# A change to a kernel

A Trainium2 kernel in raw Bass. Each change is traced through the code before it is run; then its result is given, and at the end why.

## The inputs

From the reference program:

~~~python
kernel_name = 'mk_xattn_ffn_d4_seqx_r4_d018c2'
~~~

The reference program's inputs, by name, type and shape:

~~~text
x: float32 [8, 256, 256]
ctx_1024: float32 [8, 256, 256]
mask_BxS2_bk0: bool [8, 256]
mask_Bx1xSxS2_bf0: bool [8, 1, 256, 256]
L0_xattn_Wk: float32 [256, 256]
L0_xattn_Wq: float32 [256, 256]
L0_xattn_Wv: float32 [256, 256]
L0_xattn_Wo: float32 [256, 256]
L0_ffn_gate_w: float32 [256, 8]
L0_ffn_w1: float32 [8, 256, 1024]
L0_ffn_b1: float32 [8, 1024]
L0_ffn_w2: float32 [8, 1024, 256]
L0_ffn_b2: float32 [8, 256]
L1_xattn_ln_x_w: float32 [256]
L1_xattn_ln_x_b: float32 [256]
L1_xattn_ln_l_w: float32 [256]
L1_xattn_ln_l_b: float32 [256]
L1_xattn_Wq: float32 [256, 512]
L1_xattn_Wkv: float32 [256, 1024]
L1_xattn_q_scale: float32 [64]
L1_xattn_k_scale: float32 [64]
L1_xattn_Wo: float32 [512, 256]
L1_xattn_ln_o_w: float32 [256]
L1_xattn_ln_o_b: float32 [256]
L1_ffn_W_in: float32 [256, 1024]
L1_ffn_b_in: float32 [1024]
L1_ffn_W_out: float32 [1024, 256]
L1_ffn_b_out: float32 [256]
L2_xattn_ln_media_w: float32 [256]
L2_xattn_ln_media_b: float32 [256]
L2_xattn_ln_lat_w: float32 [256]
L2_xattn_ln_lat_b: float32 [256]
L2_xattn_Wq: float32 [256, 512]
L2_xattn_Wk: float32 [256, 512]
L2_xattn_Wv: float32 [256, 512]
L2_xattn_Wout: float32 [512, 256]
L2_ffn_Wg: float32 [256, 8]
L2_ffn_bg: float32 [8]
L2_ffn_W1: float32 [8, 256, 512]
L2_ffn_b1: float32 [8, 512]
L2_ffn_W2: float32 [8, 512, 256]
L2_ffn_b2: float32 [8, 256]
L3_xattn_wq_w: float32 [256, 256]
L3_xattn_wq_b: float32 [256]
L3_xattn_wk_w: float32 [256, 256]
L3_xattn_wk_b: float32 [256]
L3_xattn_wv_w: float32 [256, 256]
L3_xattn_wv_b: float32 [256]
L3_xattn_wo_w: float32 [256, 256]
L3_xattn_wo_b: float32 [256]
L3_xattn_ln_g: float32 [256]
L3_xattn_ln_b: float32 [256]
L3_ffn_w1: float32 [1024, 256]
L3_ffn_b1: float32 [1024]
L3_ffn_w2: float32 [256, 1024]
L3_ffn_b2: float32 [256]
~~~

## The kernel

This version passes the check below. Parts that the changes do not touch are left out, as marked.

~~~python
import numpy as np
import concourse.bass as bass
import concourse.mybir as mybir
from contextlib import ExitStack
ACT = mybir.ActivationFunctionType
ALU = mybir.AluOpType
AX = mybir.AxisListType
F32 = mybir.dt.float32
F32R = mybir.dt.float32r
BF16 = mybir.dt.bfloat16
U8 = mybir.dt.uint8
I32 = mybir.dt.int32
# ... lines 13 to 33 left out
    def __init__(self, sem, step=1, base=0):
        self.sem, self.step, self.base = sem, step, base
    def after(self, n):
        return Flag(self.sem, self.step, self.base + n * self.step)
class Seat:
    def __init__(self, e, sem):
        self.e, self.sem, self.n, self.met = e, sem, 0, {}
    def wait_ge(self, flag, n):
        value = flag.base + n * flag.step
        if n > 0 and self.met.get(id(flag.sem), 0) < value:
            self.e.wait_ge(flag.sem, value)
            self.met[id(flag.sem)] = value
# ... lines 46 to 49 left out
    def settle(self, n=None):
        n = self.n if n is None else n
# ... lines 52 to 61 left out
    def bank(self, k):
        return self.banks[self.at[k] % len(self.banks)]
# ... lines 64 to 66 left out
def region(base, own=F32):
    state = [0]
    def take(words, dt=own, **dims):
# ... lines 70 to 72 left out
        if dt is not own:
# ... lines 74 to 84 left out
class Core:
    def __init__(self, nc, io, out, ctx):
# ... lines 87 to 99 left out
        self.ident = sb("ident", [128, 128])
# ... lines 101 to 123 left out
    def arena(self, name, words, dt=F32):
        if self.scope is None:
# ... lines 126 to 140 left out
        o, _ = COLS[name]
# ... lines 142 to 145 left out
    def bank(self, i):
        return self.banks[i][:, :]
    def stats(self, v, dst, src, t, flag=None):
        v.chain(v.e.bn_stats(self.st[:, t % 8, :], src))
        ins = v.e.bn_aggr(dst, self.st[:, t % 8, :])
        if flag is not None:
# ... lines 152 to 155 left out
    def residual(self, v, t, src, heir, flag=None):
        if flag is None:
            v.chain(v.e.tensor_tensor(self.X[:, t, :], src, self.X[:, t, :], ALU.add))
        else:
            v.e.tensor_tensor(self.X[:, t, :], src, self.X[:, t, :], ALU.add).then_inc(flag[0].sem, 1)
            v.wait_ge(*flag)
        if heir:
            self.stats(v, self.mv[:, t, :], self.X[:, t, :], t, self.stat_of[heir] if t % 4 == 3 else None)
# ... lines 164 to 170 left out
            if n != name:
                seat.wait_ge(f, 1)
    def pass_(self, seat, name):
        self.raise_(seat, name)
        self.meet(seat, name)
class Norm:
    def __init__(self, k, tag, slots, affine=None, twice=False, fresh=False, hook=None):
        self.k, self.slots, self.affine, self.twice, self.fresh, self.hook = k, slots, affine, twice, fresh, hook
        self.source = None
        self.stat = k.flag("n_stat", 4)
        self.rsd = k.flag("n_rs", 4)
        self.tok = k.flag("n_tok", 4)
        self.tr = k.flag("n_tr", 8)
        self.ha = k.flag("n_ha", 4)
        self.hd = k.flag("n_hd", 4)
        k.stat_of[tag] = self.stat
    def keep(self, t):
        return self.slots[t % len(self.slots)]
    def order(self):
        for i in range(6):
            for what, g in (("stat", i), ("norm", i - 1), ("turn", i - 2)):
                if 0 <= g < 4:
                    yield what, g
    def pe(self, t, behind=None):
        k = self.k
        for g in range(4):
            for c in k.setup.between(g) if self.fresh else ():
                k.setup.group_pe(t, c)
            t.wait_ge(self.tok, g + 1)
            for c in range(2):
                b = k.banks[(2 * g + c) % 4]
                if g >= 2:
                    t.wait_ge(self.ha if c == 0 else self.hd, g - 1)
                for j in range(4):
                    ins = t.e.transpose(b[:, j * 128:(j + 1) * 128], self.keep(4 * g + j)[:, c * 128:(c + 1) * 128], k.ident[:, :])
                ins.then_inc(self.tr.sem, 1)
            if behind and g:
                behind(g - 1)
        if behind:
            behind(3)
    def dv(self, v, amid=None):
        k = self.k
        for what, g in self.order():
            T = range(4 * g, 4 * g + 4)
# ... lines 215 to 221 stand in the diff
                v.chain(ins)
# ... lines 223 to 228 stand in the diff
                    v.wait_ge(self.tr, 2 * (g - len(self.slots) // 4) + 2)
                    if self.hook:
                        v.settle()
                for t in T:
                    ins = v.e.tensor_scalar(self.keep(t), k.X[:, t, :], k.mv[:, t, 0:1], k.rs[:, t:t + 1], ALU.subtract, ALU.mult)
                ins.then_inc(self.tok.sem, 1)
                if amid and g == 0:
                    amid()
            elif what == "turn":
                if self.hook:
                    v.wait_ge(self.tok, g + 1)
                    for t in T:
                        self.hook(v, t, self.keep(t))
                v.wait_ge(self.tr, 2 * g + 2)
                o, i = k.HT[:, 1, g * 512:(g + 1) * 512], k.bank((2 * g + 1) % 4)
                if self.affine:
                    w, b = self.affine
                    ins = v.e.tensor_scalar(o, i, k.col(w, 1), k.col(b, 1), ALU.mult, ALU.add)
                else:
                    ins = v.e.tensor_copy(o, i)
                ins.then_inc(self.hd.sem, 1)
    def ac(self, a):
        k = self.k
        for g in range(4):
            for c in k.setup.between(g) if self.fresh else ():
                k.setup.group_ac(a, c)
            a.wait_ge(self.tr, 2 * g + 1)
            o, i = k.HT[:, 0, g * 512:(g + 1) * 512], k.bank((2 * g) % 4)
            if self.affine:
                w, b = self.affine
                ins = a.e.activation(o, i, ACT.Identity, scale=k.col(w, 0), bias=k.col(b, 0))
            else:
                ins = a.e.activation(o, i, ACT.Copy)
            ins.then_inc(self.ha.sem, 1)
    def po(self, g):
        k, eps = self.k, 1e-5
        for j in range(4):
            dst, var = k.rs[:, 4 * j:4 * j + 4], k.mv[:, 4 * j:4 * j + 4, 1]
            g.wait_ge(self.stat, j + 1)
            if self.twice:
                g.chain(g.e.tensor_scalar(dst, var, 1.0 + eps, eps * eps, ALU.mult, ALU.add))
            else:
                g.chain(g.e.tensor_scalar(dst, var, eps, None, ALU.add))
            g.e.tensor_tensor(dst, dst, k.nhalf[:, 0:4], ALU.pow).then_inc(self.rsd.sem, 1)
# ... lines 273 to 275 left out
class Setup:
    def __init__(self, k):
        self.k = k
        self.idn, self.cst, self.causal = k.dma("b2", 1), k.dma("cst", 4), k.dma("mk", 1)
# ... lines 280 to 290 left out
        k.setup = self
    def sp(self, s):
        k, io = self.k, self.k.io
        s.e.dma_start(k.ident[:, :], io["consts"][:, 0:128]).then_inc(self.idn.sem, 16)
# ... lines 295 to 317 left out
        g.wait_ge(self.cst_, 1)
        k.rstd(g, k.crs[:, :], k.cmv[:, :, 1], 16, self.crs)
    def dv(self, v):
        k = self.k
        v.e.memset(k.onesbb[:, :], 1.0)
        v.e.memset(k.onesf[:, :], 1.0)
        v.e.memset(k.nhalf[:, :], -0.5).then_inc(self.made.sem, 1)
    def group_dv(self, v, g):
        v.wait_ge(self.tr, 2 * g + 2)
        v.e.tensor_copy(self.k.ctxT[:, 1, g * 512:(g + 1) * 512], self.k.bank(4 + (2 * g + 1) % 4)).then_inc(self.cd.sem, 1)
    def stats_dv(self, v, i):
        k, T = self.k, (2 * i, 2 * i + 1)
        if i < 8:
            for t in T:
                ins = v.e.bn_stats(k.st[:, t % 8, :], self.ctx0[:, t, :])
            v.chain(ins)
            for t in T:
                ins = v.e.bn_aggr(k.cmv[:, t, :], k.st[:, t % 8, :])
            if i < 7:
                v.chain(ins)
            else:
                ins.then_inc(self.cst_.sem, 1)
        elif i == 8:
            v.wait_ge(self.cst, 4)
            v.e.tensor_copy(k.ids[:, :, :], k.small[:, 640:672].rearrange("p (c t) -> p c t", c=2))
            v.e.tensor_copy(k.identb[:, :], k.ident[:, :])
            v.e.tensor_scalar(k.rev[:, :], k.iota[:, 0:8], -1.0, 8.0, ALU.mult, ALU.add)
    def ac(self, a):
        c = self.k.io["ctx"].rearrange("(t p) d -> p t d", p=128)
        for g in range(4):
            a.e.dma_start(self.ctx0[:, 4 * g:4 * g + 4, :], c[:, 4 * g:4 * g + 4, :]).then_inc(self.ctx[g].sem, 16)
    def group_ac(self, a, g):
        a.wait_ge(self.tr, 2 * g + 1)
        a.e.activation(self.k.ctxT[:, 0, g * 512:(g + 1) * 512], self.k.bank(4 + (2 * g) % 4), ACT.Copy).then_inc(self.ca.sem, 1)
    def pe(self, t):
        t.wait_ge(self.idn, 1)
    def group_pe(self, t, g):
        k = self.k
        t.wait_ge(self.ctx[g], 1)
        for c in range(2):
            b = k.bank(4 + (2 * g + c) % 4)
            if g >= 2:
                t.wait_ge(self.ca if c == 0 else self.cd, g - 1)
            for j in range(4):
# ... lines 362 to 368 stand in the diff
        self.k = k
        r = region(k.arena("l0", 14720))
        rb = region(k.WB)
        self.On, self.OnT = rb(512, a=2, n=256), rb(512, j=2, n=256)
        rb(3072)
        self.norm = Norm(k, "l0", tiles(rb(2048, t=8, d=256)), fresh=True)
        self.K = [r(512, c=2, n=256) for _ in range(2)]
        self.Q = [[r(512, c=2, n=256) for _ in range(2)] for _ in range(2)]
        self.V = [r(1024, t=2, h=16, d=32) for _ in range(2)]
        self.P = [r(512) for _ in range(8)]
        self.PT = [r(512) for _ in range(4)]
        self.O = [rb(1024, q=4, n=256) for _ in range(2)]
        self.causal = k.small[:, 0:512].rearrange("p (a n) -> p a n", a=2)
        self.mx, self.rc = k.small[:, 512:528], [k.small[:, 528 + 16 * i:544 + 16 * i] for i in range(2)]
        f = k.flag
        self.scored, self.maxed, self.exped, self.turned = f("scored", 128), f("maxed", 128), f("exped", 128), f("turned", 128)
        self.pt, self.ptd, self.pved, self.oev = f("pt", 96), f("l0_ptd", 32), f("pved", 32), f("oev", 16)
        self.km, self.qm, self.vm = f("keys", 8), f("queries", 8), f("p_vmm", 8)
        self.kd, self.qa, self.qd, self.va = f("lo", 8), f("hi", 8), f("p_cxn", 8), f("p_val", 8)
        self.ott, self.onrm, self.ont, self.ona = f("ztr", 16), f("p_nrm", 16), f("p_cxt", 8), f("p_cxe", 8)
        self.opd, self.ores = f("outp", 8), f("res", 8)
        self.vzero = f("l0_vzero", 1)
        self.first = [("K", 0, 0), ("Q", 0, 0), ("V", 0, 0)]
        self.last = [("ot", 7, 0), ("ot", 7, 1), ("on", 7, 0), ("out", 7, 0)]
        self.steps = [self.step(n) for n in range(self.QUADS + 2)]
        takes = list(self.first)
        for n, (a, b) in enumerate(self.steps):
            own = [("unit", 4 * (n - 1) + x, 0) for x in range(4)] if 0 <= n - 1 < self.QUADS else []
            takes += own[0:2] + a + own[2:4] + b
        self.T = Turns((5, 6, 7), takes + self.last)
        k.leave()
    def step(self, n):
        b, q = divmod(n, 4)
        a, z = [], []
        if b < 7:
            a += {0: [("K", b + 1, 0)], 1: [("Q", b + 1, 0)], 3: [("V", b + 1, 0)]}.get(q, [])
        if q >= 2 and 1 <= b:
            z += [("ot", b - 1, 0), ("ot", b - 1, 1)] if q == 2 else [("on", b - 1, 0)]
        if q == 1 and b >= 2:
            z += [("out", b - 2, 0)]
        return a, z
    def free(self, t, key):
        was = self.T.before(key)
        if was is None:
# ... lines 413 to 436 left out
    def pe_piece(self, t, kind, b, j):
        k, u = self.k, self.k.setup
        bk = k.bank(self.T.bank((kind, b, j)))
# ... lines 440 to 456 left out
        elif kind == "ot":
            t.wait_ge(self.oev, 2 * b + 2)
            for q in range(4):
                ins = t.e.transpose(bk[:, q * 128:(q + 1) * 128], self.O[b % 2][:, q, j * 128:(j + 1) * 128], k.ident[:, :])
            ins.then_inc(self.ott.sem, 1)
        elif kind == "on":
            t.wait_ge(self.onrm, 2 * b + 2)
            for i in range(2):
                for a in range(2):
                    ins = t.e.transpose(bk[:, i * 256 + a * 128:i * 256 + (a + 1) * 128], self.On[:, a, i * 128:(i + 1) * 128], k.ident[:, :])
# ... lines 467 to 473 left out
    def pe(self, t):
# ... lines 475 to 477 left out
        t.wait_ge(k.setup.ca, 4)
        t.wait_ge(k.setup.cd, 4)
        for p in self.first:
            self.pe_piece(t, *p)
        for n, (mid, end) in enumerate(self.steps):
# ... lines 483 to 486 left out
            for x in range(4):
# ... lines 488 to 491 left out
                if 0 <= u < 4 * self.QUADS:
# ... lines 493 to 495 left out
                    for j in range(4):
                        o = 2 * (j % 2) + j // 2
                        ins = t.e.transpose(T[:, o * 128:(o + 1) * 128], self.P[u % 8][:, j * 128:(j + 1) * 128], k.ident[:, :])
# ... lines 499 to 505 left out
        b, c, o, _ = self.heads(n)
# ... lines 507 to 517 left out
        b, _, _, heads = self.heads(n)
# ... lines 519 to 534 left out
        bk = k.bank(self.T.bank((kind, b, j)))
# ... lines 536 to 549 left out
    def ac(self, a):
        k = self.k
        self.norm.ac(a)
        a.wait_ge(k.setup.cst, 4)
# ... lines 554 to 582 left out
    def dv_piece(self, v, kind, b, j):
        k = self.k
        bk = k.bank(self.T.bank((kind, b, j)))
# ... lines 586 to 601 left out
        elif kind == "out":
            v.wait_ge(self.opd, b + 1)
            k.residual(v, 2 * b, bk[:, 0:256], "e0")
            k.residual(v, 2 * b + 1, bk[:, 256:512], "e0", (self.ores, b + 1))
    def dv(self, v):
# ... lines 607 to 612 left out
        v.wait_ge(k.setup.cst, 4)
        v.wait_ge(k.setup.causal, 1)
# ... lines 615 to 617 left out
        for n, (mid, end) in enumerate(self.steps):
# ... lines 619 to 628 left out
            for p in mid:
                self.dv_piece(v, *p)
            u = 4 * (n - 1) + 2
            if 0 <= u < 4 * self.QUADS:
                self.turn_out(v, u)
                v.e.tensor_copy(self.PT[2], k.bank(self.T.bank(("unit", u, 0)))).then_inc(self.ptd.sem, 1)
            for p in end:
                self.dv_piece(v, *p)
            k.setup.stats_dv(v, n)
        for p in self.last:
            self.dv_piece(v, *p)
    def po(self, g):
        self.norm.po(g)
        self.k.setup.factors(g)
    def sp(self, s):
        pass
class Experts:
    SHIFTED, SELECTED, PLACED, KNOWN, GATED = 1, 2, 3, 4, 5
    def __init__(self, k, tag, heir, ff, topk, nt, temp, bias, nwb):
        self.k, self.tag, self.heir, self.ff, self.topk, self.nt, self.temp, self.bias, self.nwb = \
            k, tag, heir, ff, topk, nt, temp, bias, nwb
        n = self.n = 16 * topk
        nf = self.nf = ff // 128
        self.nw = 4 * ff + nf
        A = k.arena(tag + "a", 14880)
        r = region(A[:, 0:6656] if topk == 2 else A[:, 0:10752])
        self.Hn = A[:, 10752:14880].rearrange("p (t d) -> p t d", t=16)
        self.norm = Norm(k, tag, tiles(self.Hn[:, :, 0:256]))
        self.w = [k.WB[:, i * 4104:(i + 1) * 4104] for i in range(2)] + [r(4104)] if ff == 1024 else \
            [k.WB[:, i * 2052:(i + 1) * 2052] for i in range(4)]
        self.gb = [r(ff, f=nf, n=128) for _ in range(2)]
        self.gw = k.gates[:, 0 if tag == "e0" else 1, :].rearrange("p (k n) -> p k n", k=2)
        self.L, self.G, self.E = (r(128, t=16, e=8) for _ in range(3))
        self.M = r(128 * topk, c=topk, t=16, e=8)
        self.S = r(128 * topk, c=topk, t=16, e=8)
        self.gv = k.small[:, 672:672 + 16 * topk].rearrange("p (c t) -> p c t", c=topk)
        self.m1, self.d = r(16), r(16)
        self.selb = r(64 * topk, dt=BF16)
        self.I = [r(8 * n, t=n, e=8) for _ in range(2)]
        self.nb = [r(8) for _ in range(3)]
        self.pos, self.ex = r(n, dt=I32), r(nt, dt=I32)
        self.posf, self.cmpb, self.exf = r(n), r(8 * nt, i=nt, e=8), r(nt)
        self.b2 = r(256)
        self.xs = [r(258) for _ in range(3)]
# ... lines 673 to 679 stand in the diff
        self.Y = [A[:, o:o + 4096].rearrange("p (t d) -> p t d", t=16) for o in (10752, 6656)[0:topk]]
        self.beside = ()
        self.cleared = (k.setup.z0, 3) if tag == "e0" else (k.setup.z2, 5)
        self.a_b2 = k.dma("b2", 1)
        self.ax = [k.dma(f"ex{i}", len(range(i, nt, 3))) for i in range(3)]
        self.aw = [k.dma(f"ew{i}", len(range(i, nt, nwb))) for i in range(nwb)]
        self.ay = [k.dma(f"ey{i}", len(range(i, nt, 3))) for i in range(3)]
        self.sc = k.dma("scatter", n)
        self.ag = [k.dma(f"gather{i}", 1) for i in range(4 * topk)]
        f = k.flag
# ... lines 690 to 697 stand in the diff
        k.leave()
    def pe(self, t):
        k, nf = self.k, self.nf
        self.fence.pass_(t, "pe")
        self.norm.pe(t, lambda g: self.logits_pe(t, g))
        for other in self.beside:
            other.first_pe(t)
        bk, n = k.bank(7), self.n
        t.wait_ge(self.routing, self.SELECTED)
        t.e.matmul(bk[:, 0:8 * n], k.trib[:, :], self.selb, start=True, stop=True)
# ... lines 708 to 732 stand in the diff
        for i in range(self.nt):
            if i + 1 < self.nt:
                self.up_pe(t, i + 1)
# ... lines 736 to 749 stand in the diff
        self.norm.ready(t, 4 * g)
        for i in range(4 * g, 4 * g + 4):
            for c in range(2):
                ins = t.e.matmul(bk[:, i * 8:(i + 1) * 8], k.HT[:, c, i * 128:(i + 1) * 128], self.gw[:, c, :], start=c == 0, stop=c == 1)
        if g == 3:
            ins.then_inc(self.logits.sem, 1)
    def turn_pe(self, t, i):
        k, x = self.k, self.xs[i % 3]
# ... lines 758 to 765 stand in the diff
            ins = t.e.transpose(T[:, c * 128:(c + 1) * 128], x[:, c * 128:(c + 1) * 128], k.ident[:, :])
        ins.then_inc(self.xt_t.sem, 1)
    def up_pe(self, t, i):
        k, ff, nq = self.k, self.ff, self.nq
        w = self.w[i % self.nwb]
        t.wait_ge(self.aw[i % self.nwb], i // self.nwb + 1)
        t.wait_ge(self.xt_d, i + 1)
        for q in range(nq):
            at = i * nq + q
            bk = k.bank(at % 4)
            t.wait_ge(self.gel, 4 * (at - 3))
            for j in range(4):
                ft = 4 * q + j
                for c in range(2):
                    ins = t.e.matmul(bk[:, j * 128:(j + 1) * 128], w[:, c * ff + ft * 128:c * ff + ft * 128 + 128],
                                     self.xT[i % 2][:, c, :], start=c == 0, stop=c == 1)
            ins.then_inc(self.up_q.sem, 1)
    def ac(self, a):
        k, nf, nq = self.k, self.nf, self.nq
        self.fence.pass_(a, "ac")
        self.norm.ac(a)
# ... lines 787 to 793 stand in the diff
            for q in range(nq):
                at = i * nq + q
                a.wait_ge(self.up_q, at + 1)
                for j in range(4):
                    ft = 4 * q + j
                    a.e.activation(g[:, ft, :], k.bank(at % 4)[:, j * 128:(j + 1) * 128], ACT.Gelu,
                                   bias=w[:, 4 * self.ff + ft:4 * self.ff + ft + 1]).then_inc(self.gel.sem, 1)
    def over(self, x):
        return x.rearrange("p (t o) -> p t o", o=1).to_broadcast([128, 16, 8])
    def select(self, v):
        k, e, L, E, M, S = self.k, v.e, self.L, self.E, self.M, self.S
        topk, m1, bc = self.topk, self.m1, self.over
        revb = k.rev[:, :].rearrange("p (o e) -> p o e", o=1).to_broadcast([128, 16, 8])
        v.wait_ge(self.logits, 1)
        lg = k.bank(7)[:, 0:128].rearrange("p (t e) -> p t e", e=8)
        if self.bias is not None:
            v.chain(e.tensor_tensor(L, lg, self.bias.rearrange("p (o e) -> p o e", o=1).to_broadcast([128, 16, 8]), ALU.add))
            v.chain(e.tensor_scalar(L, L, 1.0 / self.temp, None, ALU.mult))
        else:
            v.chain(e.tensor_copy(L, lg))
        v.chain(e.tensor_reduce(m1, L, AX.X, ALU.max))
        e.tensor_tensor(E, L, bc(m1), ALU.subtract).then_inc(self.routing.sem, 1)
        for c in range(topk):
            if c:
                v.chain(e.tensor_scalar(S[:, 0, :, :], M[:, c - 1, :, :], -3.0e38, None, ALU.mult))
                v.chain(e.tensor_tensor(L, L, S[:, 0, :, :], ALU.add))
                v.chain(e.tensor_reduce(m1, L, AX.X, ALU.max))
            v.chain(e.tensor_tensor(M[:, c, :, :], L, bc(m1), ALU.is_equal))
            v.chain(e.tensor_tensor(M[:, c, :, :], M[:, c, :, :], revb, ALU.mult))
            v.chain(e.tensor_reduce(m1, M[:, c, :, :], AX.X, ALU.max))
            v.chain(e.tensor_tensor(M[:, c, :, :], M[:, c, :, :], bc(m1), ALU.is_equal))
    def worth(self, v):
        e, G, E, M, S = v.e, self.G, self.E, self.M, self.S
        topk, d, gv, bc = self.topk, self.d, self.gv, self.over
        v.wait_ge(self.exped, 1)
        v.chain(e.tensor_reduce(d, E, AX.X, ALU.add))
        v.chain(e.reciprocal(d, d))
        v.chain(e.tensor_tensor(E, E, bc(d), ALU.mult))
        for c in range(topk):
            v.chain(e.tensor_tensor(S[:, c, :, :], E, M[:, c, :, :], ALU.mult))
            v.chain(e.tensor_reduce(gv[:, c, :], S[:, c, :, :], AX.X, ALU.add))
        if topk == 2:
            v.chain(e.tensor_tensor(d, gv[:, 0, :], gv[:, 1, :], ALU.add))
            v.chain(e.tensor_scalar(d, d, 1e-9, None, ALU.add))
# ... lines 838 to 841 left out
            e.tensor_tensor(G, S[:, 0, :, :], bc(d), ALU.mult).then_inc(self.routing.sem, 1)
        else:
            e.tensor_copy(G, S[:, 0, :, :]).then_inc(self.routing.sem, 1)
    def route(self, v):
        k, e, n, nt, I, nb = self.k, v.e, self.n, self.nt, self.I, self.nb
        Mf = self.M.rearrange("p c t e -> p (c t) e")
        e.tensor_copy(self.selb, Mf.rearrange("p t e -> p (t e)")).then_inc(self.routing.sem, 1)
        v.wait_ge(self.counted, 1)
        bk = k.bank(7)
        pre = bk[:, 0:8 * n].rearrange("p (t e) -> p t e", e=8)
        tot = bk[:, 256:256 + 8 * n].rearrange("p (t e) -> p t e", e=8)
        v.chain(e.tensor_copy(I[0], tot))
        cur, s = 0, 1
        while s < n:
            o, i = I[1 - cur], I[cur]
            e.tensor_tensor(o[:, s:n, :], i[:, s:n, :], i[:, 0:n - s, :], ALU.add)
            v.chain(e.tensor_copy(o[:, 0:s, :], i[:, 0:s, :]))
            cur, s = 1 - cur, s * 2
        inc, exc = I[cur], I[1 - cur]
        v.chain(e.tensor_tensor(exc, inc, tot, ALU.subtract))
        v.chain(e.tensor_tensor(exc, exc, pre, ALU.add))
        v.chain(e.tensor_scalar(nb[0], inc[:, n - 1, :], 63.5, 1.0 / 128, ALU.add, ALU.mult))
        v.chain(e.tensor_scalar(nb[0], nb[0], MAGIC, MAGIC, ALU.add, ALU.subtract))
        v.chain(e.tensor_copy(nb[1], nb[0]))
        cur, s = 1, 1
        while s < 8:
            o, i = nb[3 - cur], nb[cur]
            e.tensor_tensor(o[:, s:8], i[:, s:8], i[:, 0:8 - s], ALU.add)
            v.chain(e.tensor_copy(o[:, 0:s], i[:, 0:s]))
            cur, s = 3 - cur, s * 2
        T = nb[cur]
        v.chain(e.tensor_tensor(nb[0], T, nb[0], ALU.subtract))
        v.chain(e.tensor_scalar(nb[0], nb[0], 128.0, None, ALU.mult))
        v.chain(e.tensor_tensor(exc, exc, nb[0].rearrange("p (o e) -> p o e", o=1).to_broadcast([128, n, 8]), ALU.add))
        v.chain(e.tensor_tensor(exc, exc, Mf, ALU.mult))
        v.chain(e.tensor_reduce(self.posf, exc, AX.X, ALU.add))
        e.tensor_copy(self.pos, self.posf).then_inc(self.routing.sem, 1)
        v.chain(e.tensor_tensor(self.cmpb[0:1, :, :], T[0:1, :].rearrange("p (o e) -> p o e", o=1).to_broadcast([1, nt, 8]),
                                k.iota[0:1, 0:nt].rearrange("p (i o) -> p i o", o=1).to_broadcast([1, nt, 8]), ALU.is_le))
        v.chain(e.tensor_reduce(self.exf[0:1, :], self.cmpb[0:1, :, :], AX.X, ALU.add))
        e.tensor_scalar(self.ex[0:1, :], self.exf[0:1, :], 7.0, None, ALU.min).then_inc(self.routing.sem, 1)
    def dv(self, v):
        k, nf, nt, topk = self.k, self.nf, self.nt, self.topk
        self.fence.pass_(v, "dv")
        self.norm.dv(v)
        self.select(v)
        self.route(v)
# ... lines 889 to 909 stand in the diff
            if i + 2 < nt:
# ... lines 911 to 916 stand in the diff
    def finish(self, v, g):
        k, topk, T = self.k, self.topk, range(4 * g, 4 * g + 4)
        for c in range(topk):
            v.wait_ge(self.ag[topk * g + c], 1)
            for t in T:
                ins = v.e.scalar_tensor_tensor(out=k.X[:, t, :], in0=self.Y[c][:, t, :], scalar=self.gv[:, c, t:t + 1], in1=k.X[:, t, :],
                                               op0=ALU.mult, op1=ALU.add)
            v.chain(ins)
        for t in T:
            ins = v.e.bn_stats(k.st[:, t % 8, :], k.X[:, t, :])
        v.chain(ins)
        for t in T:
            ins = v.e.bn_aggr(k.mv[:, t, :], k.st[:, t % 8, :])
        ins.then_inc(k.stat_of[self.heir].sem, 1)
    def turn_dv(self, v, i):
        k = self.k
        v.wait_ge(self.xt_t, i + 1)
# ... lines 934 to 939 stand in the diff
        k, n = self.k, self.n
        self.fence.pass_(g, "po")
        self.norm.po(g)
        g.wait_ge(self.routing, self.PLACED)
        g.wait_ge(*self.cleared)
        g.wait_ge(self.norm.tok, 4)
        for c in range(self.topk):
            g.wait_ge(self.sc, 16 * c)
            g.chain(g.e.tensor_copy(self.Hn[:, :, 256:258].bitcast(I32),
                                    k.ids[:, c, :].rearrange("p (t o) -> p t o", o=1).to_broadcast([128, 16, 2])))
            for t in range(16):
                g.e.indirect_dma_start(out=self.h, out_offset=bass.IndirectOffsetOnAxis(ap=self.pos[:, c * 16 + t:c * 16 + t + 1], axis=0),
                                       in_=self.Hn[:, t, :], in_offset=None).then_inc(self.sc.sem, 16)
        for i in range(self.nt):
            g.wait_ge(self.yc, i + 1)
            g.e.indirect_dma_start(out=self.y, out_offset=bass.IndirectOffsetOnAxis(ap=self.place[:, i:i + 1], axis=0),
                                   in_=self.ys[i % 3], in_offset=None).then_inc(self.ay[i % 3].sem, 16)
    def load_w(self, s, i):
        w = self.w[i % self.nwb]
        s.wait_ge(self.routing, self.KNOWN)
        s.wait_ge(self.dn, i - self.nwb + 1)
        x = s.e.value_load(self.ex[0:1, i:i + 1], min_val=0, max_val=7)
        s.e.dma_start(w[:, 0:self.nw].rearrange("p (o n) -> p o n", o=1),
                      self.pack[bass.ds(x, 1), :, :].rearrange("o p n -> p o n")).then_inc(self.aw[i % self.nwb].sem, 16)
    def load_x(self, s, i):
        s.wait_ge(self.sc, self.n)
        s.wait_ge(self.xt_t, i - 2)
        s.wait_ge(self.xt_d, i - 2)
        s.e.dma_start(self.xs[i % 3], self.h[i * 128:(i + 1) * 128, :]).then_inc(self.ax[i % 3].sem, 16)
    def sp(self, s):
        self.fence.meet(s, "sp")
        s.e.dma_start(self.b2[0:8, :], self.b2d).then_inc(self.a_b2.sem, 16)
        for other in self.beside:
            other.ahead_sp(s)
        for i in range(self.nwb):
            self.load_w(s, i)
        for i in range(5):
            self.load_x(s, i)
        for i in range(self.nt):
            if i + 5 < self.nt:
                self.load_x(s, i + 5)
            if i + self.nwb < self.nt:
                self.load_w(s, i + self.nwb)
    def sp_finish(self, s):
# ... lines 984 to 990 left out
class Perceiver:
    N = 128
    def __init__(self, k, which, heir, affine_x, affine_z):
        self.k, self.which, self.heir, self.affine_x = k, which, heir, affine_x
# ... lines 995 to 1072 left out
    def free_m(self, t, key):
        was = self.M.before(key)
        if was is None:
# ... lines 1076 to 1085 left out
    def free_z(self, seat, key):
        was = self.Z.before(key)
        if was is None:
# ... lines 1089 to 1101 left out
    def pe_piece(self, t, kind, g, j, s):
        k, key = self.k, (kind, g, j)
        if kind == "context":
            if s == 1:
# ... lines 1106 to 1108 left out
                for c in range(2):
                    for i in range(2):
                        ins = t.e.transpose(bk[:, (2 * c + i) * 128:(2 * c + i + 1) * 128], self.xn[:, i, c * 128:(c + 1) * 128], k.ident[:, :])
# ... lines 1112 to 1142 left out
        elif s == 3:
            z, T, e = self.kn[self.Z.bank(key)], k.bank(5), 3 * g + j
            was = self.U.before(key)
            if was is not None:
                t.wait_ge(self.made, 3 * was[1] + was[2] + 1)
            t.wait_ge(self.nrm, e + 1)
            for c in range(2):
                for i in range(2):
                    ins = t.e.transpose(T[:, (2 * c + i) * 128:(2 * c + i + 1) * 128], z[:, i * 256 + c * 128:i * 256 + (c + 1) * 128], k.ident[:, :])
            ins.then_inc(self.zt.sem, 1)
    def pe(self, t):
# ... lines 1154 to 1161 left out
        for i in range(0, self.N + 4, 2):
# ... lines 1163 to 1165 left out
            for x in range(2):
# ... lines 1167 to 1170 left out
                if 0 <= u < self.N:
# ... lines 1172 to 1174 left out
                    for j in range(4):
                        ins = t.e.transpose(T[:, j * 128:(j + 1) * 128], self.P[u % 4][:, j * 128:(j + 1) * 128], k.ident[:, :])
# ... lines 1177 to 1270 left out
    def dv_piece(self, v, kind, g, j, s):
        k, key = self.k, (kind, g, j)
        if kind == "context":
            if s == 0:
                v.wait_ge(self.ax, g + 1)
                v.wait_ge(k.setup.crs, 1)
# ... lines 1277 to 1280 left out
        elif kind == "out":
            if self.which == 2:
                if s == 2:
                    bk = k.bank(self.M.bank(key))
                    v.wait_ge(self.opm, g + 1)
                    k.residual(v, 2 * g, bk[:, 0:256], self.heir)
                    k.residual(v, 2 * g + 1, bk[:, 256:512], self.heir, (self.opx, g + 1))
# ... lines 1288 to 1303 left out
            elif s == 5:
                y = self.kn[self.Z.bank(key)]
                v.wait_ge(self.oa, g + 1)
                k.residual(v, 2 * g, y[:, 0:256], self.heir)
                k.residual(v, 2 * g + 1, y[:, 256:512], self.heir, (self.opx, g + 1))
# ... lines 1309 to 1401 left out
    def po(self, q):
        self.fence.pass_(q, "po")
        if self.which == 1:
            q.wait_ge(self.k.setup.rows, 1)
# ... lines 1406 to 1429 left out
class Beside:
# ... lines 1431 to 1436 left out
    def amid_pe(self, t, n):
        pass
    def amid_dv(self, v, n):
        pass
# ... lines 1441 to 1446 left out
class Layer1Ffn(Beside):
# ... lines 1448 to 1461 left out
        self.hq, self.up, self.gel, self.hidq = f("f1_hq", 4), f("up", 32), f("gel", 32), f("f1_hidq", 4)
# ... lines 1463 to 1469 left out
    def pe(self, t):
# ... lines 1471 to 1473 left out
        for c in range(2):
            for q in range(2):
# ... lines 1476 to 1478 left out
                for j in range(4):
                    ins = t.e.transpose(bk[:, j * 128:(j + 1) * 128], self.WI[:, 4 * q + j, c * 128:(c + 1) * 128], k.ident[:, :])
# ... lines 1481 to 1503 left out
    def spread_pe(self, t, dst, nth):
# ... lines 1505 to 1507 left out
        t.e.transpose(b[0:1, 0:128], dst, k.ident[:, :]).then_inc(self.amt.sem, 1)
# ... lines 1509 to 1538 left out
    def dv(self, v):
# ... lines 1540 to 1563 left out
        for n in range(4):
# ... lines 1565 to 1569 left out
            for j in range(4):
# ... lines 1571 to 1573 left out
                k.residual(v, t, k.bank(4 + t % 3)[:, 0:256], self.heir, (self.res, t + 1))
# ... lines 1575 to 1591 left out
class Layer3Attention(Beside):
# ... lines 1593 to 1596 left out
        self.norm = Norm(k, "x3", tiles(self.Hn))
        self.a_m = k.dma("mask0", 1)
        self.pen = k.small[:, 0:16]
        self.Cs = [r(512, a=2, n=256) for _ in range(2)]
        self.Qs = [r(512, a=2, n=256) for _ in range(3)]
        self.As = [k.ctxT[:, 0, b * 256:(b + 1) * 256] for b in range(8)]
        self.ys = [r(256) for _ in range(6)]
        f = k.flag
        self.km, self.vm, self.qm = f("keys", 8), f("x3_vm", 8), f("queries", 8)
        self.kb, self.vb, self.qb = f("x3_kb", 8), f("x3_vb", 8), f("x3_qb", 8)
        self.am, self.ad, self.cm, self.ca = f("x3_am", 8), f("x3_ad", 8), f("x3_cm", 8), f("x3_ca", 8)
        self.om, self.od, self.st, self.rn = f("outp", 8), f("x3_od", 8), f("ost", 8), f("orn", 8)
        self.yn, self.ya, self.res = f("oy", 8), f("oa", 8), f("res", 8)
        self.penned = f("x3_pen", 1)
        self.fence = Fence(k)
        walk = []
        for i in range(10):
            for what, b in (("Q", i), ("C", i - 1), ("O", i - 2)):
                if 0 <= b < 8:
                    walk.append((what, b))
        self.R = Turns((4, 5, 6, 7, 0, 1, 2, 3), walk)
        k.leave()
    def places(self, free):
        r = region(free.rearrange("p t d -> p (t d)"))
        self.Ks, self.Vs = ([r(512, a=2, n=256) for _ in range(2)] for _ in range(2))
        self.mk = r(1024, dt=U8, t=16, n=256)
    def weights(self, W, ready):
        (self.wq, self.wk, self.wv, self.wo), self.ready_w = W, ready
    def free(self, t, key):
        was = self.R.before(key)
        if was is not None:
            what, b = was
            t.wait_ge({"Q": self.qb, "C": self.ca, "O": self.od}[what], b + 1)
    def keys_pe(self, t, b):
        k, lo = self.k, b * 256
        t.wait_ge(*self.ready_w)
        for h, w, flag, was in ((0, self.wk, self.km, self.kb), (1, self.wv, self.vm, self.vb)):
            bk = k.bank(2 * (b % 2) + h)
            t.wait_ge(was, b - 1)
            for a in range(2):
                for c in range(2):
                    ins = t.e.matmul(bk[:, a * 256:(a + 1) * 256], k.ctxT[:, c, lo + a * 128:lo + (a + 1) * 128], w[:, c, :],
                                     start=c == 0, stop=c == 1)
            ins.then_inc(flag.sem, 1)
    def first_pe(self, t):
# ... lines 1642 to 1648 stand in the diff
            t.wait_ge(self.kb, b + 1)
            t.wait_ge(self.vb, b + 1)
            for c in range(2):
                for a in range(2):
                    ins = t.e.matmul(k.bank(6)[:, c * 128:(c + 1) * 128], K[:, a, c * 128:(c + 1) * 128], V[:, a, c * 128:(c + 1) * 128],
                                     start=a == 0, stop=a == 1)
            ins.then_inc(self.am.sem, 1)
        if b + 2 < 8:
            self.keys_pe(t, b + 2)
        if b == 8:
            t.wait_ge(self.ad, 8)
    def keys_dv(self, v, b):
        k = self.k
        for h, dst, bias, done, flag in ((0, self.Ks, "bk", self.km, self.kb), (1, self.Vs, "bv", self.vm, self.vb)):
            v.wait_ge(done, b + 1)
            v.wait_ge(self.am, b - 1)
            bk = k.bank(2 * (b % 2) + h)
            v.e.tensor_tensor(dst[b % 2], bk.rearrange("p (a n) -> p a n", a=2),
                              k.row(bias).rearrange("p (o n) -> p o n", o=1).to_broadcast([128, 2, 256]), ALU.add).then_inc(flag.sem, 1)
    def first_dv(self, v):
# ... lines 1669 to 1675 stand in the diff
                              k.blk[:, :].rearrange("p (o n) -> p o n", o=1).to_broadcast([128, 2, 128]), ALU.mult).then_inc(self.ad.sem, 1)
        if b + 2 < 8:
            self.keys_dv(v, b + 2)
    def step_dv(self, v, i):
        if i == 0:
            v.wait_ge(self.a_m, 1)
            v.mark(v.e.tensor_reduce(self.pen, self.mk, AX.X, ALU.max))
        elif i == 1:
            v.settle()
            v.e.tensor_scalar(self.pen, self.pen, -3.0e38, 3.0e38, ALU.mult, ALU.mult).then_inc(self.penned.sem, 1)
    def pe(self, t):
        k = self.k
        self.fence.pass_(t, "pe")
        self.norm.pe(t)
        t.wait_ge(*self.ready_w)
        for i in range(10):
            if i == 2:
                self.norm.ready(t, 15)
            if i < 8:
                lo = i * 256
                bk = k.bank(self.R.bank(("Q", i)))
                self.free(t, ("Q", i))
                self.norm.ready(t, 2 * i)
                for c in range(2):
                    for d in range(2):
                        ins = t.e.matmul(bk[:, c * 256:(c + 1) * 256], self.wq[:, d, c * 128:(c + 1) * 128], k.HT[:, d, lo:lo + 256],
                                         start=d == 0, stop=d == 1)
                ins.then_inc(self.qm.sem, 1)
            b = i - 1
            if 0 <= b < 8:
                bk = k.bank(self.R.bank(("C", b)))
                self.free(t, ("C", b))
                t.wait_ge(self.ad, b + 1)
                t.wait_ge(self.qb, b + 1)
                for c in range(2):
                    ins = t.e.matmul(bk[:, c * 256:(c + 1) * 256], self.As[b][:, c * 128:(c + 1) * 128], self.Qs[b % 3][:, c, :],
                                     start=True, stop=True)
                ins.then_inc(self.cm.sem, 1)
            b = i - 2
            if 0 <= b < 8:
                bk = k.bank(self.R.bank(("O", b)))
                self.free(t, ("O", b))
                t.wait_ge(self.ca, b + 1)
                for a in range(2):
# ... lines 1720 to 1740 left out
    def dv(self, v):
# ... lines 1742 to 1744 left out
        for i in range(10):
# ... lines 1746 to 1775 left out
            if 0 <= b < 8:
                y = self.rows_of(b)
                v.wait_ge(self.ya, b + 1)
                k.residual(v, 2 * b, y[0], self.heir)
                k.residual(v, 2 * b + 1, y[1], self.heir, (self.res, b + 1))
    def rows_of(self, b):
        return [self.ys[2 * b % 6 + a] for a in range(2)]
    def po(self, g):
# ... lines 1784 to 1786 left out
        for i in range(9):
# ... lines 1788 to 1794 left out
            for y in self.rows_of(b):
                g.chain(g.e.tensor_tensor(y, y, k.row("lng"), ALU.mult))
                ins = g.e.tensor_tensor(y, y, k.row("lnb"), ALU.add)
                if y is self.rows_of(b)[0]:
# ... lines 1799 to 1802 left out
class Layer3Ffn(Beside):
# ... lines 1804 to 1826 left out
        self.xn, self.up, self.hd, self.gel = f("f3_xn", n), f("up", n), f("f3_h", n), f("gel", n)
# ... lines 1828 to 1836 left out
        self.T = Turns((4, 5), takes)
# ... lines 1838 to 1879 left out
    def pe(self, t):
        k = self.k
        self.fence.pass_(t, "pe")
        for i, s in self.walk():
            if s in (8, 20):
# ... lines 1885 to 1888 left out
                if was is not None:
# ... lines 1890 to 2012 left out
        self.k, self.base, self.after, self.loads = k, region(base), after, []
# ... lines 2014 to 2024 left out
def build(nc, io, out):
    ctx = ExitStack()
    with ctx:
        k = Core(nc, io, out, ctx)
        setup = Setup(k)
# ... lines 2030 to 2056 left out
        e0.beside, e2.beside = (f1,), (f3, x3)
        x3.places(e2.Y[1])
        stages = (setup, l0, e0, p1, f1, p2, e2, x3, f3)
        loads = (setup.sp, l0.sp, wa.sp, e0.sp, p1.sp_first, e0.sp_finish, wb.sp, p1.sp, p2.sp_first, wc.sp, p2.sp,
# ... lines 2061 to 2153 left out
~~~

## The check

Each version is built for the chip and then run in the instruction-level simulator with its race detector on. The run must end, and the outputs must be finite and agree with the reference within bounds. A version can fail by a data race, a semaphore race, a deadlock, NaN or inf, wrong values, a read of memory that it has not written, or a refusal by the build. The simulator fills memory that was never written with NaN and refuses most reads of bytes that still belong to an earlier tile.

## Change 1, to the kernel above

~~~diff
--- before.py
+++ after.py
@@ -215,7 +215,6 @@
             if what == "stat" and self.source:
                 self.source(v, g)
             elif what == "stat" and self.fresh:
-                k.setup.group_dv(v, g)
                 v.wait_ge(k.setup.x[g], 1)
                 for t in T:
                     ins = v.e.bn_stats(k.st[:, t % 8, :], k.X[:, t, :])
@@ -223,6 +222,7 @@
                 for t in T:
                     ins = v.e.bn_aggr(k.mv[:, t, :], k.st[:, t % 8, :])
                 ins.then_inc(self.stat.sem, 1)
+                k.setup.group_dv(v, g)
             elif what == "norm":
                 v.wait_ge(self.rsd, g + 1)
                 if 4 * g >= len(self.slots):
@@ -362,7 +362,7 @@
                 ins = t.e.transpose(b[:, j * 128:(j + 1) * 128], self.ctx0[:, 4 * g + j, c * 128:(c + 1) * 128], k.ident[:, :])
             ins.then_inc(self.tr.sem, 1)
     def between(self, g):
-        return (0, 1) if g == 0 else (g + 1,) if g < 3 else ()
+        return (0, 1, 2) if g == 0 else (3,) if g == 1 else ()
 class Layer0Attention:
     QUADS = 32
     def __init__(self, k):
@@ -673,7 +673,7 @@
         self.place = r(nt, dt=I32)
         self.xT = [r(256, k=2, n=128) for _ in range(2)]
         self.ys, self.first_gelu = [r(256) for _ in range(3)], r(1)
-        self.GT = self.gb[0].rearrange("p f n -> p (f n)")
+        self.GT = [r(128) for _ in range(3)]
         io = k.io
         self.pack, self.b2d = (io[a] for a in (("L0pack", "L0b2") if tag == "e0" else ("L2pack", "L2b2")))
         self.h, self.y = (k.scratch[a + tag[1]] for a in ("sorted_h", "given_y"))
@@ -690,8 +690,6 @@
         nq = self.nq = nf // 4
         self.logits, self.counted, self.exped = f("e_logits", 1), f("e_counted", 1), f("e_exped", 1)
         self.routing = f("e_routing", 5)
-        self.gtt, self.gtd = f("e_gtt", 4), f("e_gtd", 4)
-        self.bias_mm, self.bias_add = f("e_bias_mm", 8), f("e_bias_add", 8)
         self.xt_t, self.xt_d = f("e_xt_t", nt), f("e_xt_d", nt)
         self.up_q, self.gel, self.dn, self.yc = f("up", nt * nq), f("gel", nt * nf), f("down", nt), f("y", nt)
         self.fence = Fence(k)
@@ -708,25 +706,9 @@
         t.e.matmul(bk[:, 256:256 + 8 * n], k.onesbb[:, :], self.selb, start=True, stop=True).then_inc(self.counted.sem, 1)
         t.wait_ge(self.a_b2, 1)
         t.wait_ge(self.routing, self.GATED)
-        for other in self.beside:
-            other.amid_pe(t, -1)
-        for h in range(0, 16, nf):
-            for i in range(h, h + nf):
-                if i % 4 == 0:
-                    t.wait_ge(self.gtd, i // 4)
-                ins = t.e.transpose(bk[0:8, (i % 4) * 128:(i % 4 + 1) * 128], self.G[:, i, :], k.ident[:, :])
-                if i % 4 == 3:
-                    ins.then_inc(self.gtt.sem, 1)
-            for i in range(h, h + nf, 2):
-                y = k.bank(4 + i // 2 % 2)
-                t.wait_ge(self.bias_add, i // 2 - 1)
-                t.wait_ge(self.gtd, (h + nf) // 4)
-                for a in range(2):
-                    ins = t.e.matmul(y[:, a * 256:(a + 1) * 256], self.GT[0:8, (i + a - h) * 128:(i + a + 1 - h) * 128],
-                                     self.b2[0:8, :], start=True, stop=True)
-                ins.then_inc(self.bias_mm.sem, 1)
-                for other in self.beside:
-                    other.amid_pe(t, i // 2)
+        for n in range(9):
+            for other in self.beside:
+                other.amid_pe(t, n)
         self.turn_pe(t, 0)
         self.up_pe(t, 0)
         self.turn_pe(t, 1)
@@ -736,14 +718,16 @@
             if i + 2 < self.nt:
                 self.turn_pe(t, i + 2)
             y, w = k.bank(4 + i % 2), self.w[i % self.nwb]
-            if i < 2:
-                t.wait_ge(self.bias_add, 7 + i)
             t.wait_ge(self.yc, i - 1)
+            if self.biased(i) is not None:
+                t.e.matmul(y[:, 256:512], self.GT[i % 3][0:8, :], self.b2[0:8, :], start=True, stop=True)
             for c in range(nf):
                 t.wait_ge(self.gel, i * nf + c + 1)
                 ins = t.e.matmul(y[:, 0:256], self.gb[i % 2][:, c, :], w[:, 2 * self.ff + c * 256:2 * self.ff + (c + 1) * 256],
                                  start=c == 0, stop=c == nf - 1)
             ins.then_inc(self.dn.sem, 1)
+    def biased(self, i):
+        return i - 2 if 2 <= i < 18 else None
     def logits_pe(self, t, g):
         k, bk = self.k, self.k.bank(7)
         t.wait_ge(k.setup.gates, 2)
@@ -758,8 +742,9 @@
         T = k.bank(6 + i % 2)
         t.wait_ge(self.ax[i % 3], i // 3 + 1)
         t.wait_ge(self.xt_d, i - 1)
-        if i < 2:
-            t.wait_ge(self.gtd, 4)
+        t.wait_ge(self.routing, self.GATED)
+        if self.biased(i) is not None:
+            t.e.transpose(T[0:8, 256:384], self.G[:, self.biased(i), :], k.ident[:, :])
         for other in self.beside:
             other.block_pe(t, i, T)
         for c in range(2):
@@ -787,7 +772,6 @@
         a.wait_ge(self.routing, self.SHIFTED)
         a.e.activation(self.E, self.E, ACT.Exp).then_inc(self.exped.sem, 1)
         a.e.activation(self.first_gelu, k.nhalf[:, 0:1], ACT.Gelu)
-        a.wait_ge(self.bias_mm, 8)
         for i in range(self.nt):
             w, g = self.w[i % self.nwb], self.gb[i % 2]
             a.wait_ge(self.dn, i - 1)
@@ -889,21 +873,9 @@
         for other in self.beside:
             other.first_dv(v)
         self.worth(v)
-        for other in self.beside:
-            other.amid_dv(v, -1)
-        bk = k.bank(7)
-        for h in range(0, 16, nf):
-            v.wait_ge(self.bias_mm, h // 2)
-            for i in range(h + 3, h + nf, 4):
-                v.wait_ge(self.gtt, i // 4 + 1)
-                v.e.tensor_copy(self.GT[0:8, (i - 3 - h) * 128:(i + 1 - h) * 128], bk[0:8, :]).then_inc(self.gtd.sem, 1)
-            for i in range(h, h + nf, 2):
-                y = k.bank(4 + i // 2 % 2)
-                v.wait_ge(self.bias_mm, i // 2 + 1)
-                k.residual(v, i, y[:, 0:256], None)
-                k.residual(v, i + 1, y[:, 256:512], None, (self.bias_add, i // 2 + 1))
-                for other in self.beside:
-                    other.amid_dv(v, i // 2)
+        for n in range(9):
+            for other in self.beside:
+                other.amid_dv(v, n)
         self.turn_dv(v, 0)
         self.turn_dv(v, 1)
         for i in range(nt):
@@ -911,6 +883,8 @@
                 self.turn_dv(v, i + 2)
             v.wait_ge(self.dn, i + 1)
             v.wait_ge(self.ay[i % 3], i // 3)
+            if self.biased(i) is not None:
+                k.residual(v, self.biased(i), k.bank(4 + i % 2)[:, 256:512], None)
             v.e.tensor_copy(self.ys[i % 3], k.bank(4 + i % 2)[:, 0:256]).then_inc(self.yc.sem, 1)
             for other in self.beside:
                 other.step_dv(v, i)
@@ -934,6 +908,8 @@
         v.wait_ge(self.up_q, (i - 1) * self.nq)
         for other in self.beside:
             other.block_dv(v, i, k.bank(6 + i % 2))
+        if self.biased(i) is not None:
+            v.e.tensor_copy(self.GT[i % 3][0:8, :], k.bank(6 + i % 2)[0:8, 256:384])
         v.e.tensor_copy(self.place[:, i:i + 1], self.xs[i % 3][:, 256:257].bitcast(I32))
         v.e.tensor_copy(self.xT[i % 2], k.bank(6 + i % 2)[:, 0:256].rearrange("p (k n) -> p k n", k=2)).then_inc(self.xt_d.sem, 1)
     def po(self, g):
@@ -1642,7 +1618,7 @@
         for b in range(2):
             self.keys_pe(t, b)
     def amid_pe(self, t, n):
-        k, b = self.k, n + 1
+        k, b = self.k, n
         if b < 8:
             K, V = self.Ks[b % 2], self.Vs[b % 2]
             t.wait_ge(self.ad, b)
@@ -1669,7 +1645,7 @@
         for b in range(2):
             self.keys_dv(v, b)
     def amid_dv(self, v, n):
-        k, b = self.k, n + 1
+        k, b = self.k, n
         if b < 8:
             v.wait_ge(self.am, b + 1)
             v.e.tensor_tensor(self.As[b].rearrange("p (c n) -> p c n", c=2), k.bank(6)[:, 0:256].rearrange("p (c n) -> p c n", c=2),
~~~

### Trace

1. The hunks, in order.
   - `Norm.dv`: `group_dv(v, g)` moves from before the fresh statistics to after them. It touches `setup.tr`, `cd` and banks 5 and 7.
   - `between`: context groups become (0,1,2) at g=0, (3) at g=1, none later.
   - `self.GT`: an alias of `gb[0]` becomes three tiles of 128 words.
   - Flags `gtt`, `gtd`, `bias_mm`, `bias_add` go.
   - `Experts.pe`: the gate-transpose and bias loop goes; `amid_pe` runs for n=0..8.
   - Main PE loop: a bias matmul into `y[:, 256:512]` for 2<=i<18; the `bias_add` wait goes.
   - `turn_pe`: a GATED wait replaces `gtd`; a transpose of G goes into `T[0:8, 256:384]`.
   - `ac`: the `bias_mm` wait goes.
   - `dv`: the bias loop goes; a residual per block is added; `turn_dv` copies GT.
   - `Layer3Attention.amid_*`: b = n instead of n+1.

2. Does the new context order deadlock? PE at g=0 runs `group_pe` 0 and 1 without an evacuation wait, then group 2, which needs `ca`>=1 and `cd`>=1. ACT runs `group_ac` 0,1,2 before it waits for the norm's `tr`, so `ca` reaches 1. DVE's first item is stat 0: statistics on X, then `group_dv(0)` on `setup.tr`>=2, which gives `cd`=1. Nothing in those statistics waits for PE.

3. Next, DVE takes stat 1 with `group_dv(1)` (`tr`>=4, already met), then norm 0, giving `tok`=1. PE passes `tok`>=1, transposes, then at g=1 runs group 3 on `ca`>=2 and `cd`>=2. DVE stat 2 needs `setup.tr`>=6, from group 2, issued before PE's tok wait. Stat 3 needs 8, from group 3, issued before PE waits for tok 2. PE's g=2 needs `hd`>=1 from turn 0, which follows norm 1. ACT's `group_ac(3)` waits for 7. Every wait points backwards; all four groups are still issued once, in order.

4. Does PE overwrite a context bank too soon? Group 2 uses banks 4 and 5, released by group 0's `ca` and `cd`; group 3 uses 6 and 7, released by value 2. Norm transposes use banks 0 to 3. No shared bank.

5. Does GT fit? For topk 2, `Y[1]` starts at 6656, and ff=512 is the size consistent with that region. With nt taken as 40: gb 1024, L/G/E 384, M and S 512, m1/d 32, selb 128, I 512, nb 24, pos/ex 72, posf/cmpb/exf 392, b2 256, xs 774, place 40, xT 512, ys and first_gelu 769. That is 5431 words; plus 384 is 5815, under 6656. For topk 1 with ff=1024 and nt=24 the same list with the extra weight slot reaches 9775, then 10159, under 10752. The margins are 841 and 593 words, or 3364 and 2372 bytes.

6. Who writes GT before its first read? `turn_dv(2)` copies `T[0:8, 256:384]` into `GT[2]`, then copies xT with the `xt_d` increment. PE in iteration 2 has already run `up_pe(3)`, which waits for `xt_d`>=4, before the matmul reads `GT[2]`. The increment sits on a later DVE instruction; the Trainium skill's PSUM page calls VectorE's queue strict FIFO, and its VectorE page holds the next op until the pipeline empties. Partitions 0:8 written match 0:8 read.

7. Can GT be overwritten early? `turn_dv(5)` rewrites `GT[2]` in DVE iteration 3. DVE iteration 2 has waited for `dn`>=3, attached to a matmul issued after block 2's bias matmul. The last, block 17, uses `GT[2]` similarly. Three slots suffice.

8. Does the second start flag spoil the bias? The bias writes columns 256:512 with `start=True`; c=0 then starts columns 0:256 of the same bank. The skill's PSUM page says `first_mm` clears bits over the bank, not data. The bias group is already finished and receives no later add, so its values remain. The same rule covers the gate transpose followed by x transposes in T.

9. Is bank y guarded? PE block 2 waits for `yc`>=1, set by DVE after copying block 0. For block 4 it waits for `yc`>=3; DVE's residual for block 2 is issued and chained before that increment. DVE reads after `dn`>=i+1. Without `bias_add`, blocks 0 and 1 find no earlier writer of banks 4 and 5 in the printed routing code; the previous stage's use lies behind `fence.pass_`.

10. Bank 7 loses `gtd`. `turn_pe(1)` now waits for GATED. DVE reads `pre` and `tot` in `route` and raises GATED after `worth`, so bank 7 is drained. Later turns wait for `xt_d`>=i-1, whose increment follows the GT copy. In e2, bank 6 is held by x3: b=8 waits `ad`>=8 before `turn_pe(0)`.

11. Does shifting `amid` lose a trip? Formerly n was -1 then 0..7, giving b=0..8; now n=0..8 gives b=0..8 again. PE and DVE both run nine. At b=7 PE waits `kb`>=8, `vb`>=8, so banks 0 to 3 are drained before `up_pe(0)`. No other override of `amid` is printed.

12. ACT no longer waits for `bias_mm`. That wait protected `gb[0]` while it doubled as GT; GT is now separate. `gel` still waits for `up_q` and `dn`.

13. Is the bias complete and added once? i=2..17 gives t=0..15. G is unchanged after GATED, and `b2` has its `a_b2` wait. X was consumed by `norm.dv` earlier on DVE, and `finish` is not called in this loop, so adding later does not change the sum. For 16 or 32 routed tiles nt exceeds 17.

14. Does `other.block_pe(t, i, T)` touch `T[0:8, 256:384]`? It runs after G's transpose, and `block_dv` reads before GT is copied. Columns 0:256 belong to x, so a hook's result must lie in 256:512. Its body is left out. An overlap in blocks 2..17 would replace gates with other finite numbers; nothing printed shows one.

15. Waits, slots and banks close in the printed lines. The riskiest new access is the GT read, closed by `xt_d`>=i+2 in `up_pe(i+1)`; its reuse is closed by `dn`. The remaining doubt is the unseen column range of `block_pe`, which would surface as wrong values. The forecast is a pass.

Verdict before the run: it passes the check (chance of passing: 70 in 100).

### Result

The version passed the check. It also gave the right result on a Trainium2 chip.

## Why change 1 passed

A near version failed with a data race:

~~~text
RaceCondition: Single-core race (core 0)
WRITE(e0a) without proper synchronization with prior op READ(e0a) which is PE instruction #1472, but this WRITE is only synchronized with PE instructions through #1471.
Prior Instruction I-1958 :  PE Matmult wait:S[y]>=1 out=[dt.float32@bank4_set+256:[[512, 128], [1, 256]]] in=[dt.float32@e0a_set+7430:[[14880, 8], [1, 256]], dt.float32@e0a_set+9764:[[14880, 8], [1, 128]]] start_tensor_calc=True stop_tensor_calc=True tile_size=(32, 128) tile_position=(0, 0) 
Current Instruction I-9690 : DVE TensorCopy wait:S[up]>=6 out=[dt.float32@e0a_set+9764:[[14880, 8], [1, 128]]] in=[dt.float32@bank6_set+256:[[512, 8], [1, 128]]] 
~~~

From that version to this one:

~~~diff
--- before.py
+++ after.py
@@ -674,5 +674,5 @@
         self.xT = [r(256, k=2, n=128) for _ in range(2)]
         self.ys, self.first_gelu = [r(256) for _ in range(3)], r(1)
-        self.GT = [r(128) for _ in range(2)]
+        self.GT = [r(128) for _ in range(3)]
         io = k.io
         self.pack, self.b2d = (io[a] for a in (("L0pack", "L0b2") if tag == "e0" else ("L2pack", "L2b2")))
@@ -721,5 +721,5 @@
             t.wait_ge(self.yc, i - 1)
             if self.biased(i) is not None:
-                t.e.matmul(y[:, 256:512], self.GT[i % 2][0:8, :], self.b2[0:8, :], start=True, stop=True)
+                t.e.matmul(y[:, 256:512], self.GT[i % 3][0:8, :], self.b2[0:8, :], start=True, stop=True)
             for c in range(nf):
                 t.wait_ge(self.gel, i * nf + c + 1)
@@ -910,5 +910,5 @@
             other.block_dv(v, i, k.bank(6 + i % 2))
         if self.biased(i) is not None:
-            v.e.tensor_copy(self.GT[i % 2][0:8, :], k.bank(6 + i % 2)[0:8, 256:384])
+            v.e.tensor_copy(self.GT[i % 3][0:8, :], k.bank(6 + i % 2)[0:8, 256:384])
         v.e.tensor_copy(self.place[:, i:i + 1], self.xs[i % 3][:, 256:257].bitcast(I32))
         v.e.tensor_copy(self.xT[i % 2], k.bank(6 + i % 2)[:, 0:256].rearrange("p (k n) -> p k n", k=2)).then_inc(self.xt_d.sem, 1)
~~~

The weakest place is reuse of a `GT` slot. PE issues `turn_pe(i + 2)` just before block i's bias matmul, and DVE runs `turn_dv(v, i + 2)` before `v.wait_ge(self.dn, i + 1)`. So the copy for block i+2 is ordered after block i's predecessors on PE, not after the bias matmul itself.

With `i % 2`, blocks i and i+2 share a slot. The message fits blocks 2 and 4: I-1958 waits `S[y]>=1` (`yc`, i-1=1, so i=2) and writes `bank4_set+256`. I-9690 waits `S[up]>=6`, which is (4-1)*2 with two quarters per block. Both touch `e0a_set+9764`. The write is synchronized through PE #1471, likely the last transpose of `turn_pe(4)`; the read is #1472, one later.

With `self.GT = [r(128) for _ in range(3)]`, the same slot is next written by `turn_dv` for block i+3, in DVE trip i+1. Trip i has by then passed `v.wait_ge(self.dn, i + 1)`, and that increment sits on a matmul issued after block i's bias matmul. The Trainium skill's TensorE page says matmuls complete in program order. The deciding rule comes from the code: when another engine reads a slot, its rewrite must lie behind a wait that covers the last read.

The trace in hindsight. The forecast was right. Step 7 decided it, and its counts hold: block 5 rewrites `GT[2]` in DVE trip 3, after trip 2's `dn`>=3.

Step 5, "nt=24": `b2` at 7430 and `GT` at 9764 fit nt=23, so the total is 10148 and the margin 604 words, 2416 bytes. Its 40 for topk 2 was a guess.

Step 6, "holds the next op until the pipeline empties": the same page says this gap is no data-visibility fence. The increment sits on the second copy after the `GT` copy; that page measured one intervening op as enough for a read on the same engine, and the run reported no race on PE's read.

Steps 9, 11 and 14 leaned on left-out fence, hook and `block_pe` bodies; the pass settles those doubts for this run.

To carry over. When a per-block buffer replaces a shared one, take the writer's run-ahead and the waits it has passed before rewriting a slot, and check that one of them covers the slot's previous reader.
